# A change to a kernel

A Trainium2 kernel in Tile. Each change is traced through the code before it is run; then its result is given, and at the end why.

## The inputs

From the reference program:

~~~python
kernel_name = 'mk_macaron_d1_jaxref_r8_cac156'
_drawn_inputs = setup_inputs
def setup_inputs(seed: int=0):
    np.random.seed(seed)
    _w = jnp.asarray
    def _L0_attn_setup():
        import jax, jax.numpy as jnp
        import numpy as np
        B, M, D, H, K, V = (4, 256, 128, 16, 64, 64)
        key = jax.random.key(seed)
        ks = jax.random.split(key, 5)
        return {'x': jax.random.normal(ks[0], (B, M, D), dtype=jnp.float32), 'P_q': jax.random.normal(ks[1], (H, D, K), dtype=jnp.float32) * 0.02, 'P_k': jax.random.normal(ks[2], (H, D, K), dtype=jnp.float32) * 0.02, 'P_v': jax.random.normal(ks[3], (H, D, V), dtype=jnp.float32) * 0.02, 'P_o': jax.random.normal(ks[4], (H, D, V), dtype=jnp.float32) * 0.02}
    _L0_attn_in = _L0_attn_setup()
    def _L0_ffn_setup():
        import jax, jax.numpy as jnp
        import numpy as np
        B, S, H = (2, 256, 128)
        E, F, K = (64, 64, 8)
        G, TG = (8, 4)
        SCALE = 2.5
        F_SH = 64
        def _gate(x, gate_w, gate_bias):
            scores = jax.nn.sigmoid(x @ gate_w.T)
            sc = scores + gate_bias[None, :]
            T = x.shape[0]
            group_scores = jax.lax.top_k(sc.reshape(T, G, E // G), 2)[0].sum(-1)
            _, gidx = jax.lax.top_k(group_scores, TG)
            gmask = jnp.zeros((T, G), sc.dtype).at[jnp.arange(T)[:, None], gidx].set(1.0)
            smask = jnp.repeat(gmask, E // G, axis=1)
            masked = jnp.where(smask > 0, sc, -jnp.inf)
            _, tidx = jax.lax.top_k(masked, K)
            tw = jnp.take_along_axis(scores, tidx, axis=1)
            tw = tw / (tw.sum(-1, keepdims=True) + 1e-20)
            return (tidx, tw * SCALE)
        key = jax.random.key(seed)
        ks = jax.random.split(key, 9)
        def w(k, shape, fan_in):
            return jax.random.normal(k, shape, jnp.float32) / np.float32(np.sqrt(fan_in))
        return {'hidden_states': jax.random.normal(ks[0], (B, S, H), jnp.float32), 'gate_w': w(ks[1], (E, H), H), 'gate_bias': jax.random.normal(ks[2], (E,), jnp.float32) * 0.01, 'We_gate': w(ks[3], (E, H, F), H), 'We_up': w(ks[4], (E, H, F), H), 'We_down': w(ks[5], (E, F, H), F), 'Ws_gate': w(ks[6], (H, F_SH), H), 'Ws_up': w(ks[7], (H, F_SH), H), 'Ws_down': w(ks[8], (F_SH, H), F_SH)}
    _L0_ffn_in = _L0_ffn_setup()
    _d = {'L0_attn_x': _L0_attn_in['x'], 'L0_attn_P_q': _L0_attn_in['P_q'], 'L0_attn_P_k': _L0_attn_in['P_k'], 'L0_attn_P_v': _L0_attn_in['P_v'], 'L0_attn_P_o': _L0_attn_in['P_o'], 'L0_ffn_gate_w': _L0_ffn_in['gate_w'], 'L0_ffn_gate_bias': _L0_ffn_in['gate_bias'], 'L0_ffn_We_gate': _L0_ffn_in['We_gate'], 'L0_ffn_We_up': _L0_ffn_in['We_up'], 'L0_ffn_We_down': _L0_ffn_in['We_down'], 'L0_ffn_Ws_gate': _L0_ffn_in['Ws_gate'], 'L0_ffn_Ws_up': _L0_ffn_in['Ws_up'], 'L0_ffn_Ws_down': _L0_ffn_in['Ws_down']}
    _x0 = _d['L0_attn_x']
    _d['L0_attn_x'] = jax.random.normal(jax.random.fold_in(jax.random.key(seed), 1), (16, 256, 128), dtype=_x0.dtype)
    del _x0
    return _d
def setup_inputs(seed=0):
    import zlib
    import numpy as np
    out = dict(_drawn_inputs(seed))
    spreads = {}
    factors = {'L0_attn_P_q': 6.67, 'L0_attn_P_k': 8.0}
    for name, (base, spread) in spreads.items():
        noise = np.random.default_rng([zlib.crc32(name.encode()), seed]).standard_normal(out[name].shape)
        drawn = base * np.exp(spread * noise) if base else spread * noise
        out[name] = jnp.asarray(drawn.astype(out[name].dtype))
    for name, factor in factors.items():
        out[name] = (out[name] * factor).astype(out[name].dtype)
    return out
~~~

## The kernel

This version passes the check below. Parts that the changes do not touch are left out, as marked.

~~~python
from contextlib import ExitStack
import concourse.bass as bass
import concourse.tile as tile
from concourse import mybir
from concourse.bass import ds
from concourse.bass_types import dram_disjoint_views
from concourse.masks import make_identity
from concourse._compat import with_exitstack
F32 = mybir.dt.float32
F16 = mybir.dt.float16
BF16 = mybir.dt.bfloat16
I32 = mybir.dt.int32
AF = mybir.ActivationFunctionType
ALU = mybir.AluOpType
AX = mybir.AxisListType
ENG = mybir.EngineType
PSUM = bass.MemoryType.PSUM
P = 128
D = 128
B = 16
H = 16
NE = 64
G = 8
EPG = 8
# ... lines 25 to 35 stand in the diff
    tc: tile.TileContext,
    x_in: bass.AP,
    P_q: bass.AP,
    P_k: bass.AP,
    P_v: bass.AP,
    P_o: bass.AP,
    gate_w: bass.AP,
    gate_bias: bass.AP,
    We_gate: bass.AP,
    We_up: bass.AP,
    We_down: bass.AP,
    Ws_gate: bass.AP,
    Ws_up: bass.AP,
    Ws_down: bass.AP,
    out: bass.AP,
# ... lines 51 to 56 stand in the diff
    ps = ctx.enter_context(tc.tile_pool(name="ps", bufs=2, space=PSUM))
    def pst(tag, shape, dt=F32, bufs=2):
        return ps.tile(shape, dt, tag=tag, name="ps" + tag, bufs=bufs)
    def psA(shape, dt=F32):
        return pst("A", shape, dt, 2)
    def psB(shape, dt=F32):
        return pst("B", shape, dt, 2)
    def psC(shape, dt=F32):
        return pst("C", shape, dt, 2)
    def psD(shape, dt=F32):
# ... lines 67 to 79 stand in the diff
                if g is None:
                    more = False
# ... lines 82 to 88 stand in the diff
    for q in range(4):
        nc.sync.dma_start(out=X[:, q * 8 : q * 8 + 8, :], in_=xv[:, q * 8 : q * 8 + 8, :])
    idf = const.tile([P, P], F32, name="idf")
    make_identity(nc, idf)
    id16 = const.tile([P, P], F16, name="id16")
    V.tensor_copy(id16, idf)
    idb = const.tile([P, P], BF16, name="idb")
    V.tensor_copy(idb, idf)
    zer = wk.tile([P, P], F32, tag="yl", name="zer", bufs=2)
    GP.memset(zer, 0.0)
    cmf = wk.tile([P, P], F32, tag="xn", name="cmf", bufs=3)
    GP.affine_select(cmf, zer, pattern=[[-1, P]], compare_op=ALU.is_ge, fill=-BIG, base=0, channel_multiplier=1)
    cmask = const.tile([P, P], BF16, name="cmask")
    V.tensor_copy(cmask, cmf)
    onef = wk.tile([P, P], F32, tag="xn", name="onef", bufs=3)
    GP.memset(onef, 1.0)
    ones16 = const.tile([P, P], F16, name="ones16")
    V.tensor_copy(ones16, onef)
    trf = wk.tile([P, P], F32, tag="xn", name="trf", bufs=3)
    GP.affine_select(trf, onef, pattern=[[1, P]], compare_op=ALU.is_gt, fill=0.0, base=0, channel_multiplier=-1)
    tri16 = const.tile([P, P], F16, name="tri16")
# ... lines 110 to 124 stand in the diff
    def split(dst_h, dst_l, src, scale=WS):
        S.activation(dst_h, src, AF.Copy, scale=scale)
        V.scalar_tensor_tensor(dst_l, src, scale, dst_h, ALU.mult, ALU.subtract)
    gwf = const.tile([NE, D], F32, name="gwf")
    nc.sync.dma_start(out=gwf, in_=gate_w)
    gw = const.tile([P, 2, NE], F16, name="gw")
    pt = psD([P, 512])
    PE.transpose(pt[:, :NE], gwf, idf[:NE, :NE])
    split(gw[:, 0, :], gw[:, 1, :], pt[:, :NE])
    def load_ffn_weights():
        for o, w in ((OG, We_gate), (OU, We_up)):
            wv = w.rearrange("(g e) d f -> d g e f", g=G)
            for g in range(G):
                st = wk.tile([P, 512], F32, tag="yg", name="wst", bufs=2)
                nc.sync.dma_start(out=st.rearrange("p (e f) -> p e f", e=EPG), in_=wv[:, g])
                split(WA[:, g, o : o + 512], WA[:, g, o + 512 : o + 1024], st)
        wv = We_down.rearrange("(g c t) f d -> (t f) g c d", g=G, c=4)
        wv = We_down.rearrange("(g c t) f d -> t f g c d", g=G, c=4)
        for g in range(G):
            st = wk.tile([P, 512], F32, tag="yg", name="wst", bufs=2)
            for t in range(2):
                nc.sync.dma_start(out=st[t * 64 : t * 64 + 64, :].rearrange("p (c d) -> p c d", c=4), in_=wv[t, :, g])
            st4 = st.rearrange("p (c d) -> p c d", c=4)
            split(WAd[:, g, :, 0, :], WAd[:, g, :, 1, :], st4)
        st = wk.tile([P, 512], F32, tag="yg", name="wst", bufs=2)
        nc.sync.dma_start(out=st[:, 0:64], in_=Ws_gate)
        nc.sync.dma_start(out=st[:, 64:128], in_=Ws_up)
        nc.sync.dma_start(out=st[0:64, 128:256], in_=Ws_down)
        nc.sync.dma_start(out=st[64:128, 128:256], in_=Ws_down)
        split(wsg[:, 0, :], wsg[:, 1, :], st[:, 0:128])
        split(wsd[:, 0, :], wsd[:, 1, :], st[:, 128:256])
    wsg = const.tile([P, 2, 128], F16, name="wsg")
    wsd = const.tile([P, 2, 128], F16, name="wsd")
    wq = const.tile([P, 2, 1024], F16, name="wq")
    wkk = const.tile([P, 2, 1024], F16, name="wkk")
    wv_ = const.tile([P, 2, 1024], F16, name="wv_")
    wo = const.tile([P, 2, 8, 128], F16, name="wo")
    def load_attn_weights():
        for dst, w, sc in ((wq, P_q, WS), (wkk, P_k, WS), (wv_, P_v, 64.0)):
            wv = w.rearrange("h d k -> d h k")
            for q in range(2):
                st = wk.tile([P, 512], F32, tag="yg", name="wst", bufs=2)
                nc.sync.dma_start(out=st.rearrange("p (h k) -> p h k", h=8), in_=wv[:, q * 8 : q * 8 + 8, :])
                split(dst[:, 0, q * 512 : q * 512 + 512], dst[:, 1, q * 512 : q * 512 + 512], st, sc)
        wv = P_o.rearrange("h d v -> d h v")
        for q in range(2):
            st = wk.tile([P, 512], F32, tag="yg", name="wst", bufs=2)
            nc.sync.dma_start(out=st.rearrange("p (h k) -> p h k", h=8), in_=wv[:, q * 8 : q * 8 + 8, :])
            pt = psD([P, 512])
            for j in range(4):
# ... lines 175 to 186 stand in the diff
        V.tensor_scalar(yi.bitcast(I32), v.bitcast(I32), 1, None, ALU.logical_shift_right)
        V.tensor_scalar(rs.bitcast(I32), yi.bitcast(I32), -1.0, float(0x5F3759DF), ALU.mult, ALU.add)
        for _ in range(3):
            V.tensor_mul(a, rs, rs)
            V.scalar_tensor_tensor(b, a, -0.5, v, ALU.mult, ALU.mult)
            V.scalar_tensor_tensor(rs, b, 1.5, rs, ALU.add, ALU.mult)
        return mv, rs
    def normalize(t, mv, rs, h, l):
        xn = wk.tile([P, D], F32, tag="xn", name="xn", bufs=3)
# ... lines 196 to 209 stand in the diff
            for i in range(4):
                for k in range(2):
                    PE.transpose(pt[:, i, k, :], r16[:, q * 4 + i, k * 128 : k * 128 + 128], id16)
            S.copy(xT, pt)
            pl = psD([P, 4, NE])
            for i in range(4):
# ... lines 216 to 222 stand in the diff
                PE.matmul(pg[:, i, :], xT[:, i, 1, :], wsg[:, 0, :], start=False, stop=False)
                PE.matmul(pg[:, i, :], xT[:, i, 0, :], wsg[:, 1, :], start=False, stop=True)
            s = wk.tile([P, 4, 64], F32, tag="ss", name="ss")
            S.activation(s, pg[:, :, 0:64], AF.Silu, scale=1.0 / WS)
            hm = wk.tile([P, 4, 64], F32, tag="sh", name="sh")
            V.tensor_mul(hm, pg[:, :, 64:128], s)
            ph = psC([P, 2, 128])
            for j in range(2):
                PE.transpose(ph[:, j, :], hm[:, 2 * j : 2 * j + 2, :].rearrange("p a b -> p (a b)"), idf)
            hh = wk.tile([P, 2, 128], F16, tag="shh", name="shh")
            hl = wk.tile([P, 2, 128], F16, tag="shl", name="shl")
            S.copy(hh, ph)
            V.tensor_sub(hl, ph, hh)
            pys = [psB([P, 2, 128]) for _ in range(2)]
            for i in range(4):
                r0 = 64 * (i % 2)
                py = pys[i % 2]
                a, b = hh[r0 : r0 + 64, i // 2, :], hl[r0 : r0 + 64, i // 2, :]
                PE.matmul(py[:, i // 2, :], a, wsd[r0 : r0 + 64, 0, :], start=True, stop=False)
                PE.matmul(py[:, i // 2, :], b, wsd[r0 : r0 + 64, 0, :], start=False, stop=False)
                PE.matmul(py[:, i // 2, :], a, wsd[r0 : r0 + 64, 1, :], start=False, stop=True)
# ... lines 244 to 255 stand in the diff
        V.tensor_tensor(mn, sc[:, :, 0:4], sc[:, :, 4:8], ALU.min)
        mq = rt.tile([P, 4, N, 2], F32, tag="r0", name="mq")
        m2, n2, l2 = mq[:, 0], mq[:, 1], mq[:, 2]
        V.tensor_tensor(m2, mx[:, :, 0:2], mx[:, :, 2:4], ALU.max)
        V.tensor_tensor(n2, mx[:, :, 0:2], mx[:, :, 2:4], ALU.min)
        V.tensor_tensor(l2, mn[:, :, 0:2], mn[:, :, 2:4], ALU.max)
        V.tensor_tensor(l2, l2, n2, ALU.max)
        m1 = rt.tile([P, N], F32, tag="r8", name="m1")
        n1 = rt.tile([P, N], F32, tag="r9", name="n1")
        V.tensor_tensor(m1, m2[:, :, 0], m2[:, :, 1], ALU.max)
        V.tensor_tensor(n1, m2[:, :, 0], m2[:, :, 1], ALU.min)
# ... lines 267 to 301 stand in the diff
            V.tensor_tensor(cum[:, t + 1, :], cum[:, t, :], sel[:, t, :], ALU.add)
        pr = psD([P, (CT + 1) * G])
        PE.matmul(pr[:, : CT * G], ones16, cum[:, :CT, :].rearrange("p t g -> p (t g)"), start=True, stop=False)
        PE.matmul(pr[:, : CT * G], tri16, sel.rearrange("p t g -> p (t g)"), start=False, stop=True)
        PE.matmul(pr[:, CT * G :], ones16, cum[:, CT, :], start=True, stop=True)
# ... lines 307 to 318 stand in the diff
        sl = rt.tile([P, CT, G], F32, tag="r24", name="sl")
        V.tensor_tensor(sl, rank[:, :CT, :], base.unsqueeze(1).to_broadcast([P, CT, G]), ALU.add)
        V.tensor_tensor(sl, sl, sel, ALU.mult)
        s8 = rt.tile([P, CT, G], F32, tag="r25", name="s8")
        for t in range(CT):
# ... lines 324 to 330 stand in the diff
        tgs = rt.tile([P, ST], F32, tag="r27", name="tgs")
        V.tensor_reduce(tgs, tgf, AX.X, ALU.add)
# ... lines 333 to 338 stand in the diff
                    out=XV[c][t * 4 + k],
                    out_offset=bass.IndirectOffsetOnAxis(ap=ix[:, t, k : k + 1], axis=0),
# ... lines 341 to 347 stand in the diff
            _, v = nc.values_load_multi_w_load_instructions(
                gid[0:1, t4 : t4 + 4], engines=[e], min_val=0, max_val=G - 1,
                skip_runtime_bounds_check_because="a group's index by construction")
# ... lines 351 to 424 stand in the diff
                    out=yg[:, k, :],
                    out_offset=None,
# ... lines 427 to 448 stand in the diff
            for i in range(2):
                PE.transpose(pt[:, 2 * k + i, :], xa[:, k, i, :], id16)
        xT = wk.tile([P, 2, 256], F16, tag="xTa", name="xTa")
        S.copy(xT.rearrange("p a b -> p (a b)"), pt.rearrange("p a b -> p (a b)"))
        vh = vones[b % 2]
        vl = wk.tile([P, 2, H, 64], F16, tag="vl", name="vl")
        def values(n, j):
            pv = psE([P, 8, 64])
            pvf = pv.rearrange("p a b -> p (a b)")
            xh, xl = xT[:, 0, n * 128 : n * 128 + 128], xT[:, 1, n * 128 : n * 128 + 128]
            js = slice(j * 512, j * 512 + 512)
            PE.matmul(pvf, xh, wv_[:, 0, js], start=True, stop=False)
# ... lines 461 to 463 left out
            S.copy(a, pv)
            V.tensor_sub(vl[:, n, j * 8 : j * 8 + 8, :], pv, a)
        ob = [wk.tile([P, H, 64], F32, tag="ob", name="ob", bufs=3) for _ in range(2)]
        def heads(hp):
            if hp % 4 == 0:
                for n in range(2):
                    values(n, hp // 4)
            pq = psA([P, 2, 256])
            for k, w in enumerate((wq, wkk)):
                hs = slice(hp * 128, hp * 128 + 128)
                PE.matmul(pq[:, k, :], w[:, 0, hs], xT[:, 0, :], start=True, stop=False)
                PE.matmul(pq[:, k, :], w[:, 0, hs], xT[:, 1, :], start=False, stop=False)
                PE.matmul(pq[:, k, :], w[:, 1, hs], xT[:, 0, :], start=False, stop=True)
            qh = wk.tile([P, 2, 256], F16, tag="hh", name="qh", bufs=3)
            ql = wk.tile([P, 2, 256], F16, tag="hl", name="ql", bufs=3)
            S.copy(qh, pq)
            V.tensor_sub(ql, pq, qh)
            yield
            prs = []
            for j in range(2):
                r = slice(64 * j, 64 * j + 64)
                pl = psB([P, 384])
                for m in range(2):
                    o = pl[:, 0:128] if m == 0 else pl[:, 128:384]
                    ms, ns = slice(m * 128, m * 128 + 128), slice(0, 128 + m * 128)
                    PE.matmul(o, qh[r, 0, ms], qh[r, 1, ns], start=True, stop=False)
                    PE.matmul(o, qh[r, 0, ms], ql[r, 1, ns], start=False, stop=False)
                    PE.matmul(o, ql[r, 0, ms], qh[r, 1, ns], start=False, stop=False)
                    PE.matmul(pl[:, 2 * m * 128 : 2 * m * 128 + 128], idb, cmask, start=False, stop=True)
                mx = wk.tile([P, 2], F32, tag="mx", name="mx", bufs=4)
                V.tensor_reduce(mx[:, 0:1], pl[:, 0:128], AX.X, ALU.max)
                V.tensor_reduce(mx[:, 1:2], pl[:, 128:384], AX.X, ALU.max)
                nb = wk.tile([P, 2], F32, tag="nb", name="nb", bufs=4)
                V.tensor_scalar(nb, mx, -QS, None, ALU.mult)
                pr = wk.tile([P, 384], F32, tag="s", name="pr", bufs=3)
                S.activation(pr[:, 0:128], pl[:, 0:128], AF.Exp, bias=nb[:, 0:1], scale=QS)
                S.activation(pr[:, 128:384], pl[:, 128:384], AF.Exp, bias=nb[:, 1:2], scale=QS)
                prs.append(pr)
            yield
            phs = []
            for j in range(2):
                pT = psC([P, 384])
                for k in range(3):
                    PE.transpose(pT[:, k * 128 : k * 128 + 128], prs[j][:, k * 128 : k * 128 + 128], idf)
                ph = wk.tile([P, 384], F16, tag="ph", name="ph", bufs=4)
                pL = wk.tile([P, 384], F16, tag="pL", name="pL", bufs=4)
                S.copy(ph, pT)
                V.tensor_sub(pL, pT, ph)
                phs.append((ph, pL))
            yield
            po = psD([P, 2, 2, 65])
            for j in range(2):
                h = hp * 2 + j
                ph, pL = phs[j]
                for m in range(2):
                    for n in range(m + 1):
                        cs = slice((m + n) * 128, (m + n) * 128 + 128)
                        PE.matmul(po[:, m, j, :], ph[:, cs], vh[:, n, h, :], start=n == 0, stop=False)
                        PE.matmul(po[:, m, j, 0:64], ph[:, cs], vl[:, n, h, :], start=False, stop=False)
# ... lines 523 to 525 left out
            for m in range(2):
                V.tensor_tensor(ob[m][:, hp * 2 : hp * 2 + 2, :], po[:, m, :, 0:64], rc[:, m].unsqueeze(2).to_broadcast([P, 2, 64]), ALU.mult)
        def project(m):
            obm = ob[m].rearrange("p a b -> p (a b)")
            oh = wk.tile([P, 8, 128], F16, tag="xr", name="oh", bufs=3)
            ol = wk.tile([P, 8, 128], F16, tag="ys", name="ol", bufs=3)
            yield
            yield
            yield
            for q in range(2):
                pt = psC([P, 4, 128])
                for k in range(4):
                    PE.transpose(pt[:, k, :], obm[:, (q * 4 + k) * 128 : (q * 4 + k) * 128 + 128], idf)
                S.copy(oh[:, q * 4 : q * 4 + 4, :], pt)
                V.tensor_sub(ol[:, q * 4 : q * 4 + 4, :], pt, oh[:, q * 4 : q * 4 + 4, :])
            yield
            py = psE([P, 128])
            for k in range(8):
                PE.matmul(py, oh[:, k, :], wo[:, 0, k, :], start=k == 0, stop=False)
                PE.matmul(py, oh[:, k, :], wo[:, 1, k, :], start=False, stop=False)
                PE.matmul(py, ol[:, k, :], wo[:, 0, k, :], start=False, stop=k == 7)
            xs = X[:, 2 * b + m, :]
            V.scalar_tensor_tensor(xs, py, 1.0 / 4096.0, xs, ALU.mult, ALU.add)
        for hp in range(H // 2):
# ... lines 550 to 573 stand in the diff
def kernel(**inputs):
    import numpy as _np
    import concourse.bacc as _bacc
    import concourse.tile as _tile
    from concourse import mybir as _mybir
    from concourse.bass_utils import run_bass_kernel_spmd as _run
    nc = _bacc.Bacc("TRN2", target_bir_lowering=False, num_devices=1)
    arrays, args = {}, []
    for name in _INS:
        a = _np.ascontiguousarray(inputs[name])
        arrays[f"in_{name}_dram"] = a
        args.append(nc.dram_tensor(f"in_{name}_dram", a.shape, _mybir.dt.from_np(a.dtype), kind="ExternalInput").ap())
    for i, (shape, dtype) in enumerate(_OUTS):
        dt = _mybir.dt.from_np(_np.dtype(dtype))
        args.append(nc.dram_tensor(f"out_{i}_dram", shape, dt, kind="ExternalOutput").ap())
# ... lines 589 to 591 left out
    got = tuple(r.results[0][f"out_{i}_dram"] for i in range(len(_OUTS)))
    return got[0]
~~~

## The check

Each version is built for the chip and then run in the instruction-level simulator with its race detector on. The run must end, and the outputs must be finite and agree with the reference within bounds. A version can fail by a data race, a semaphore race, a deadlock, NaN or inf, wrong values, a read of memory that it has not written, or a refusal by the build. The simulator fills memory that was never written with NaN and refuses most reads of bytes that still belong to an earlier tile. Tile gives a tile its slot at its first write; tiles of one tag take their slots in the order in which the code first writes them, while other ready work may be reordered; a deadlock over slots is found when the kernel is built.

## Change 1, to the kernel above

~~~diff
--- before.py
+++ after.py
@@ -25,11 +25,15 @@
 SCALE = 2.5
 EPS = 1e-5
 NT = 32
-NCHUNK = 2
-CT = NT // NCHUNK
-ST = 4 * CT + 7
+CHUNKS = (16, 16)
+NCHUNK = len(CHUNKS)
+START = tuple(sum(CHUNKS[:c]) for c in range(NCHUNK))
+CTM = max(CHUNKS)
+STM = 4 * CTM + 7
 WS = 16.0
 BIG = 1.0e30
+LAG = 3
+RATE = 2
 @with_exitstack
 def kernel_body(
     ctx: ExitStack,
@@ -51,6 +55,7 @@
 ):
     nc = tc.nc
     V, S, PE, GP = nc.vector, nc.scalar, nc.tensor, nc.gpsimd
+    HENG = V
     const = ctx.enter_context(tc.tile_pool(name="const", bufs=1))
     wk = ctx.enter_context(tc.tile_pool(name="wk", bufs=2))
     rt = ctx.enter_context(tc.tile_pool(name="rt", bufs=1))
@@ -67,13 +72,23 @@
         return pst("D", shape, dt, 1)
     def psE(shape, dt=F32):
         return pst("E", shape, dt, 1)
+    bg = []
+    def tick(n=1):
+        while n and bg:
+            if next(bg[0], bg) is bg:
+                bg.pop(0)
+            else:
+                n -= 1
+    def drain():
+        while bg:
+            tick()
     def pipe(items):
         live = []
         items = iter(items)
         more = True
         while more or live:
             for g in list(live):
-                if next(g, self_end) is self_end:
+                if next(g, live) is live:
                     live.remove(g)
             if more:
                 g = next(items, None)
@@ -82,7 +97,7 @@
                 else:
                     next(g)
                     live.append(g)
-    self_end = object()
+            tick()
     X = const.tile([P, NT, D], F32, name="X")
     xv = x_in.rearrange("b (c p) d -> p (b c) d", p=P)
     ov = out.rearrange("b (c p) d -> p (b c) d", p=P)
@@ -110,15 +125,15 @@
     V.tensor_copy(tri16, trf)
     biasb = const.tile([P, NE], F32, name="biasb")
     nc.sync.dma_start(out=biasb, in_=gate_bias.rearrange("(a e) -> a e", a=1).to_broadcast([P, NE]))
-    th128 = const.tile([P, G, CT], F32, name="th128")
-    GP.iota(th128, pattern=[[0, G], [128, CT]], base=0, channel_multiplier=0, allow_small_or_imprecise_dtypes=True)
-    XS = [nc.dram_tensor(f"xslots{c}", (ST * P, 192), F32, kind="Internal").ap() for c in range(NCHUNK)]
-    YS = [nc.dram_tensor(f"yslots{c}", (ST * P, D), F32, kind="Internal").ap() for c in range(NCHUNK)]
+    th128 = const.tile([P, G, CTM], F32, name="th128")
+    GP.iota(th128, pattern=[[0, G], [128, CTM]], base=0, channel_multiplier=0, allow_small_or_imprecise_dtypes=True)
+    XS = [nc.dram_tensor(f"xslots{c}", ((4 * CHUNKS[c] + 7) * P, 192), F32, kind="Internal").ap() for c in range(NCHUNK)]
+    YS = [nc.dram_tensor(f"yslots{c}", ((4 * CHUNKS[c] + 7) * P, D), F32, kind="Internal").ap() for c in range(NCHUNK)]
     zrow = const.tile([P, 192], F32, name="zrow")
     GP.memset(zrow, 0.0)
     for c in range(NCHUNK):
-        nc.scalar.dma_start(out=XS[c].rearrange("(p a) b -> p a b", p=P), in_=zrow.unsqueeze(1).to_broadcast([P, ST, 192]))
-    XV = {c: dram_disjoint_views(XS[c][:, :], CT * 4) for c in range(NCHUNK)}
+        nc.scalar.dma_start(out=XS[c].rearrange("(p a) b -> p a b", p=P), in_=zrow.unsqueeze(1).to_broadcast([P, 4 * CHUNKS[c] + 7, 192]))
+    XV = {c: dram_disjoint_views(XS[c][:, :], CHUNKS[c] * 4) for c in range(NCHUNK)}
     OG, OU, OD = 0, 1024, 2048
     WA = const.tile([P, G, 3072], F16, name="WA")
     WAd = WA[:, :, OD : OD + 1024].rearrange("p g (c t d) -> p g c t d", c=4, t=2)
@@ -175,12 +190,12 @@
                 PE.transpose(pt[:, j * 128 : j * 128 + 128], st[:, j * 128 : j * 128 + 128], idf)
             split(wo[:, 0, q * 4 : q * 4 + 4, :].rearrange("p a b -> p (a b)"), wo[:, 1, q * 4 : q * 4 + 4, :].rearrange("p a b -> p (a b)"), pt, 64.0)
     def ln_stats(t0, n, tag):
-        st = wk.tile([P, n, 6], F32, tag=tag + "b", name="bn", bufs=1)
+        st = wk.tile([P, n, 6], F32, tag="lb", name="bn", bufs=1)
         mv = wk.tile([P, n, 2], F32, tag=tag + "m", name="mv", bufs=2)
         for i in range(n):
             V.bn_stats(st[:, i, :], X[:, t0 + i, :])
             V.bn_aggr(mv[:, i, :], st[:, i, :])
-        w = wk.tile([P, 4, n], F32, tag=tag + "w", name="lw", bufs=1)
+        w = wk.tile([P, 4, n], F32, tag="lw", name="lw", bufs=1)
         rs = wk.tile([P, n], F32, tag=tag + "r", name="rs", bufs=2)
         v, yi, a, b = (w[:, k, :] for k in range(4))
         V.tensor_scalar(v, mv[:, :, 1], EPS, None, ALU.add)
@@ -196,14 +211,12 @@
         V.tensor_scalar(xn, X[:, t, :], mv[:, 0:1], rs, ALU.subtract, ALU.mult)
         S.copy(h, xn)
         V.tensor_sub(l, xn, h)
-    def route(c, f):
-        t0 = c * CT
-        rows = rt.tile([P, CT, 192], F32, tag="rows", name="rows", bufs=1)
-        r16 = rows[:, :, 0:128].bitcast(F16)
-        th = rt.tile([P, CT, NE], F32, tag="r0", name="th")
-        mv, rs = ln_stats(t0, CT, "lf")
-        for q in range(CT // 4):
+    def route_part(t0, ho, HT, rows, r16, mv, rs, sel_all):
+        th = rt.tile([P, HT, NE], F32, tag="r0", name="th")
+        for q in range(ho // 4, (ho + HT) // 4):
             for i in range(q * 4, q * 4 + 4):
+                if i % 2 == 0:
+                    yield
                 normalize(t0 + i, mv[:, i, :], rs[:, i : i + 1], r16[:, i, 0:128], r16[:, i, 128:256])
             xT = wk.tile([P, 4, 2, 128], F16, tag="t1", name="xTr", bufs=2)
             pt = psD([P, 4, 2, 128], F16)
@@ -216,7 +229,8 @@
                 PE.matmul(pl[:, i, :], xT[:, i, 0, :], gw[:, 0, :], start=True, stop=False)
                 PE.matmul(pl[:, i, :], xT[:, i, 1, :], gw[:, 0, :], start=False, stop=False)
                 PE.matmul(pl[:, i, :], xT[:, i, 0, :], gw[:, 1, :], start=False, stop=True)
-            S.activation(th[:, q * 4 : q * 4 + 4, :], pl, AF.Tanh, scale=0.5 / WS)
+            S.activation(th[:, q * 4 - ho : q * 4 + 4 - ho, :], pl, AF.Tanh, scale=0.5 / WS)
+            yield
             pg = psA([P, 4, 128])
             for i in range(4):
                 PE.matmul(pg[:, i, :], xT[:, i, 0, :], wsg[:, 0, :], start=True, stop=False)
@@ -244,12 +258,13 @@
             for k in range(2):
                 xs = X[:, t0 + q * 4 + k : t0 + q * 4 + 4 : 2, :]
                 V.scalar_tensor_tensor(xs, pys[k], 0.5 / (WS * WS), xs, ALU.mult, ALU.add)
-        sg = rt.tile([P, CT, NE], F32, tag="r1", name="sg")
+        sg = rt.tile([P, HT, NE], F32, tag="r1", name="sg")
         V.tensor_scalar(sg, th, 0.5, 0.5, ALU.mult, ALU.add)
-        sc = rt.tile([P, CT * G, EPG], F32, tag="r2", name="sc")
-        sc3 = sc.rearrange("p (t g) e -> p t (g e)", t=CT)
-        V.tensor_tensor(sc3, sg, biasb.unsqueeze(1).to_broadcast([P, CT, NE]), ALU.add)
-        N = CT * G
+        sc = rt.tile([P, HT * G, EPG], F32, tag="r2", name="sc")
+        sc3 = sc.rearrange("p (t g) e -> p t (g e)", t=HT)
+        V.tensor_tensor(sc3, sg, biasb.unsqueeze(1).to_broadcast([P, HT, NE]), ALU.add)
+        yield
+        N = HT * G
         mm = rt.tile([P, 2, N, 4], F32, tag="r17", name="mm")
         mx, mn = mm[:, 0], mm[:, 1]
         V.tensor_tensor(mx, sc[:, :, 0:4], sc[:, :, 4:8], ALU.max)
@@ -267,35 +282,51 @@
         l1 = rt.tile([P, N], F32, tag="r10", name="l1")
         V.tensor_tensor(l1, l2[:, :, 0], l2[:, :, 1], ALU.max)
         V.tensor_tensor(l1, l1, n1, ALU.max)
-        gs = rt.tile([P, CT, G], F32, tag="r11", name="gs")
+        gs = rt.tile([P, HT, G], F32, tag="r11", name="gs")
         V.tensor_tensor(gs.rearrange("p t g -> p (t g)"), m1, l1, ALU.add)
-        g8 = rt.tile([P, CT, G], F32, tag="r12", name="g8")
-        for t in range(CT):
+        yield
+        g8 = rt.tile([P, HT, G], F32, tag="r12", name="g8")
+        for t in range(HT):
             V.max(g8[:, t, :], gs[:, t, :])
         V.memset(g8[:, :, 4:8], -2.0 * BIG)
-        gr = rt.tile([P, CT, G], F32, tag="r13", name="gr")
-        for t in range(CT):
+        gr = rt.tile([P, HT, G], F32, tag="r13", name="gr")
+        for t in range(HT):
             V.match_replace(gr[:, t, :], g8[:, t, :], gs[:, t, :], -BIG)
+        yield
         gbig = rt.tile([P, N], F32, tag="r14", name="gbig")
-        sel = rt.tile([P, CT, G], F16, tag="r15", name="sel")
+        sel = sel_all[:, ho : ho + HT, :]
         grf = gr.rearrange("p t g -> p (t g)")
         V.tensor_scalar(sel.rearrange("p t g -> p (t g)"), grf, -0.5 * BIG, None, ALU.is_lt)
         V.tensor_scalar(gbig, sel.rearrange("p t g -> p (t g)"), 2.0 * BIG, -BIG, ALU.mult, ALU.add)
         mk = rt.tile([P, N, EPG], F32, tag="r0", name="mk")
         V.tensor_tensor(mk, sc, gbig.unsqueeze(2).to_broadcast([P, N, EPG]), ALU.min)
-        mk3 = mk.rearrange("p (t g) e -> p t (g e)", t=CT)
-        e8 = rt.tile([P, CT, 8], F32, tag="r16", name="e8")
-        mr = rt.tile([P, CT, NE], F32, tag="r17", name="mr")
-        for t in range(CT):
+        mk3 = mk.rearrange("p (t g) e -> p t (g e)", t=HT)
+        yield
+        e8 = rt.tile([P, HT, 8], F32, tag="r16", name="e8")
+        mr = rt.tile([P, HT, NE], F32, tag="r17", name="mr")
+        for t in range(HT):
             V.max(e8[:, t, :], mk3[:, t, :])
             V.match_replace(mr[:, t, :], e8[:, t, :], mk3[:, t, :], -2.0 * BIG)
+            if t % 4 == 3:
+                yield
+        yield
         V.scalar_tensor_tensor(mr, mr, -1.5 * BIG, sg, ALU.is_lt, ALU.mult)
-        ws = rt.tile([P, CT], F32, tag="r18", name="ws")
+        ws = rt.tile([P, HT], F32, tag="r18", name="ws")
         V.tensor_reduce(ws, mr, AX.X, ALU.add)
         V.tensor_scalar(ws, ws, 1e-20, None, ALU.add)
         V.reciprocal(ws, ws)
         V.tensor_scalar(ws, ws, SCALE, None, ALU.mult)
-        V.tensor_tensor(rows[:, :, 128:192], mr, ws.unsqueeze(2).to_broadcast([P, CT, NE]), ALU.mult)
+        V.tensor_tensor(rows[:, ho : ho + HT, 128:192], mr, ws.unsqueeze(2).to_broadcast([P, HT, NE]), ALU.mult)
+    def route(c, f, res):
+        t0, CT = START[c], CHUNKS[c]
+        ST = 4 * CT + 7
+        rows = rt.tile([P, CT, 192], F32, tag="rows", name="rows", bufs=1)
+        r16 = rows[:, :, 0:128].bitcast(F16)
+        mv, rs = ln_stats(t0, CT, "lf")
+        sel = rt.tile([P, CT, G], F16, tag="r15", name="sel")
+        for ho in range(0, CT, 8):
+            yield from route_part(t0, ho, min(8, CT - ho), rows, r16, mv, rs, sel)
+        yield
         cum = rt.tile([P, CT + 1, G], F16, tag="r19", name="cum")
         V.memset(cum[:, 0, :], 0.0)
         for t in range(CT):
@@ -307,12 +338,13 @@
         rank = rt.tile([P, CT + 1, G], F32, tag="r20", name="rank")
         S.copy(rank.rearrange("p t g -> p (t g)"), pr)
         tg = rt.tile([P, G, CT], F32, tag="r21", name="tg")
-        V.tensor_tensor(tg, rank[:, CT, :].unsqueeze(2).to_broadcast([P, G, CT]), th128, ALU.is_gt)
+        V.tensor_tensor(tg, rank[:, CT, :].unsqueeze(2).to_broadcast([P, G, CT]), th128[:, :, :CT], ALU.is_gt)
         end = rt.tile([P, 4, G], F32, tag="r22", name="end")
         V.tensor_reduce(end[:, 0, :], tg, AX.X, ALU.add)
         for k, d in enumerate((1, 2, 4)):
             V.tensor_copy(end[:, k + 1, :d], end[:, k, :d])
             V.tensor_tensor(end[:, k + 1, d:], end[:, k, d:], end[:, k, : G - d], ALU.add)
+        yield
         base = rt.tile([P, G], F32, tag="r23", name="base")
         V.memset(base[:, 0:1], 1.0)
         V.tensor_scalar(base[:, 1:G], end[:, 3, 0 : G - 1], 128.0, 1.0, ALU.mult, ALU.add)
@@ -324,7 +356,7 @@
             V.max(s8[:, t, :], sl[:, t, :])
         ix = rt.tile([P, CT, 4], I32, tag="ix", name="ix", bufs=2)
         V.tensor_scalar(ix, s8[:, :, 0:4], -1.0, None, ALU.add)
-        iotile = rt.tile([P, ST, G - 1], F32, tag="r17", name="iotile")
+        iotile = rt.tile([P, ST, G - 1], F32, tag="r1", name="iotile")
         GP.iota(iotile, pattern=[[1, ST], [0, G - 1]], base=0, channel_multiplier=0, allow_small_or_imprecise_dtypes=True)
         tgf = rt.tile([P, ST, G - 1], F32, tag="r2", name="tgf")
         V.tensor_tensor(tgf, iotile, end[:, 3, 0 : G - 1].unsqueeze(1).to_broadcast([P, ST, G - 1]), ALU.is_ge)
@@ -333,6 +365,8 @@
         gid = rt.tile([P, ST + 1], I32, tag="gid", name="gid", bufs=2)
         V.memset(gid[:, ST:], 0)
         V.tensor_copy(gid[:, :ST], tgs)
+        res.extend((ix, gid))
+        yield
         for t in range(CT):
             for k in range(4):
                 GP.indirect_dma_start(
@@ -341,7 +375,7 @@
                     in_=rows[:, t, :],
                     in_offset=None,
                 )
-        return ix, gid
+                yield
     def load_ids(gid, t4):
         got = []
         for e in (ENG.PE, ENG.SP):
@@ -351,74 +385,94 @@
             got.append(v)
         return got
     marks = []
-    def experts(c, gid):
+    def experts(c, gid, rate):
+        ST = 4 * CHUNKS[c] + 7
         xsv = XS[c].rearrange("(t p) w -> p t w", p=P)
         ysv = YS[c].rearrange("(t p) w -> p t w", p=P)
-        def item(t4, i, n, gv, xr, cw, ys, mk):
-            g = gv[i]
-            def W(o, w):
-                return WA[:, ds(g, 1), o : o + w].rearrange("p a b -> p (a b)")
+        st = {}
+        def load(t):
+            i = t % 4
+            if i == 0:
+                n = min(4, ST - t)
+                with ExitStack() as es:
+                    if marks:
+                        for m in marks:
+                            es.enter_context(tc.issue_after(m))
+                    gv, gs_ = load_ids(gid, t)
+                xr = wk.tile([P, 4, 128], F32, tag="xr", name="xr", bufs=3)
+                dm = nc.sync.dma_start(out=xr[:, :n, :], in_=xsv[:, t : t + n, 0:128])
+                cw = wk.tile([P, 4, EPG], F32, tag="cw", name="cw", bufs=3)
+                for k in range(n):
+                    nc.sync.dma_start(out=cw[:, k, :], in_=xsv[:, t + k, ds(gs_[k] * EPG + 128, EPG)])
+                ys = wk.tile([P, 4, 128], F32, tag="ys", name="ys", bufs=3)
+                st["blk", t // 4] = (gv, xr, cw, ys)
+                marks[:] = [None, getattr(dm, "ins", dm)]
+            gv, xr, cw, ys = st["blk", t // 4]
             xb = xr[:, i, :].bitcast(F16)
             tp = psD([P, 2, 128], F16)
             for k in range(2):
-                mk[0] = PE.transpose(tp[:, k, :], xb[:, k * 128 : k * 128 + 128], id16)
+                m = PE.transpose(tp[:, k, :], xb[:, k * 128 : k * 128 + 128], id16)
+            if i == 0:
+                marks[0] = getattr(m, "ins", m)
             xT = wk.tile([P, 2, 128], F16, tag="xT", name="xT", bufs=3)
             S.copy(xT, tp)
-            yield
+            st["x", t] = xT
+        def W(t, o, w):
+            return WA[:, ds(st["blk", t // 4][0][t % 4], 1), o : o + w].rearrange("p a b -> p (a b)")
+        def gate_up(t):
+            xT = st.pop(("x", t))
+            cw = st["blk", t // 4][2]
             pg = psA([P, 512])
             pu = psB([P, 512])
             for o, pp in ((OG, pg), (OU, pu)):
-                PE.matmul(pp, xT[:, 0, :], W(o, 512), start=True, stop=False)
-                PE.matmul(pp, xT[:, 0, :], W(o + 512, 512), start=False, stop=False)
-                PE.matmul(pp, xT[:, 1, :], W(o, 512), start=False, stop=True)
+                PE.matmul(pp, xT[:, 0, :], W(t, o, 512), start=True, stop=False)
+                PE.matmul(pp, xT[:, 0, :], W(t, o + 512, 512), start=False, stop=False)
+                PE.matmul(pp, xT[:, 1, :], W(t, o, 512), start=False, stop=True)
             s = wk.tile([P, 512], F32, tag="s", name="s", bufs=3)
             S.activation(s, pg, AF.Silu, scale=1.0 / WS)
             t1 = wk.tile([P, EPG, 64], F32, tag="t1", name="t1", bufs=2)
             V.tensor_mul(t1.rearrange("p a b -> p (a b)"), pu, s)
-            h = wk.tile([P, EPG, 64], F32, tag="h", name="h", bufs=2)
-            V.tensor_tensor(h, t1, cw[:, i, :].unsqueeze(2).to_broadcast([P, EPG, 64]), ALU.mult)
-            hf = h.rearrange("p a b -> p (a b)")
-            yield
-            ph = psC([P, 4, 128])
+            h = wk.tile([P, EPG, 64], F32, tag="h", name="h", bufs=3)
+            HENG.tensor_tensor(h, t1, cw[:, t % 4, :].unsqueeze(2).to_broadcast([P, EPG, 64]), ALU.mult)
+            st["h", t] = h.rearrange("p a b -> p (a b)")
+        def down(t, u):
+            if u >= 0:
+                hh, hl = st.pop(("hT", u))
+                py = psE([P, 256])
+                for k in range(4):
+                    PE.matmul(py, hh[:, k, :], W(u, OD + k * 256, 256), start=k == 0, stop=False)
+            if t < ST:
+                hf = st.pop(("h", t))
+                ph = psC([P, 4, 128])
             for k in range(4):
-                PE.transpose(ph[:, k, :], hf[:, k * 128 : k * 128 + 128], idf)
-            hh = wk.tile([P, 4, 128], F16, tag="hh", name="hh", bufs=3)
-            hl = wk.tile([P, 4, 128], F16, tag="hl", name="hl", bufs=3)
-            S.copy(hh, ph)
-            V.tensor_sub(hl, ph, hh)
-            yield
-            py = psE([P, 256])
-            for k in range(4):
-                PE.matmul(py, hh[:, k, :], W(OD + k * 256, 256), start=k == 0, stop=False)
-            for k in range(4):
-                mk[1] = PE.matmul(py[:, 0:128], hl[:, k, :], W(OD + k * 256, 128), start=False, stop=k == 3)
-            yl = wk.tile([P, 128], F32, tag="yl", name="yl", bufs=2)
-            S.copy(yl, py[:, 128:256])
-            V.tensor_add(ys[:, i, :], py[:, 0:128], yl)
-            if i == n - 1:
-                nc.sync.dma_start(out=ysv[:, t4 : t4 + n, :], in_=ys[:, :n, :])
-        def items():
-            for t4 in range(0, ST, 4):
-                n = min(4, ST - t4)
-                with ExitStack() as es:
-                    if marks:
-                        for m in marks[-1]:
-                            es.enter_context(tc.issue_after(m))
-                    gv, gs_ = load_ids(gid, t4)
-                xr = wk.tile([P, 4, 128], F32, tag="xr", name="xr", bufs=3)
-                dm = nc.sync.dma_start(out=xr[:, :n, :], in_=xsv[:, t4 : t4 + n, 0:128])
-                cw = wk.tile([P, 4, EPG], F32, tag="cw", name="cw", bufs=3)
-                for i in range(n):
-                    nc.sync.dma_start(out=cw[:, i, :], in_=xsv[:, t4 + i, ds(gs_[i] * EPG + 128, EPG)])
-                ys = wk.tile([P, 4, 128], F32, tag="ys", name="ys", bufs=3)
-                mk = [None, None]
-                for i in range(n):
-                    yield item(t4, i, n, gv, xr, cw, ys, mk)
-                    if i == 0:
-                        marks.append([getattr(m, "ins", m) for m in (mk[0], dm)])
-        pipe(items())
+                if t < ST:
+                    PE.transpose(ph[:, k, :], hf[:, k * 128 : k * 128 + 128], idf)
+                if u >= 0:
+                    PE.matmul(py[:, 0:128], hl[:, k, :], W(u, OD + k * 256, 128), start=False, stop=k == 3)
+            if t < ST:
+                hh = wk.tile([P, 4, 128], F16, tag="hh", name="hh", bufs=3)
+                hl = wk.tile([P, 4, 128], F16, tag="hl", name="hl", bufs=3)
+                S.copy(hh, ph)
+                V.tensor_sub(hl, ph, hh)
+                st["hT", t] = (hh, hl)
+            if u >= 0:
+                ys = st["blk", u // 4][3]
+                yl = wk.tile([P, 128], F32, tag="yl", name="yl", bufs=2)
+                S.copy(yl, py[:, 128:256])
+                V.tensor_add(ys[:, u % 4, :], py[:, 0:128], yl)
+                if u % 4 == 3 or u == ST - 1:
+                    t4 = u // 4 * 4
+                    nc.sync.dma_start(out=ysv[:, t4 : u + 1, :], in_=ys[:, : u + 1 - t4, :])
+        for i in range(ST + LAG + 1):
+            if 1 <= i <= ST:
+                gate_up(i - 1)
+            if LAG <= i:
+                down(i - LAG, i - LAG - 1)
+            if i < ST:
+                load(i)
+            tick(rate)
     def combine(c, ix, last):
-        for t in range(CT):
+        for t in range(CHUNKS[c]):
             yg = wk.tile([P, 4, 128], F32, tag="yg", name="yg", bufs=2)
             for k in range(4):
                 GP.indirect_dma_start(
@@ -427,22 +481,23 @@
                     in_=YS[c][:, :],
                     in_offset=bass.IndirectOffsetOnAxis(ap=ix[:, t, k : k + 1], axis=0),
                 )
+                yield
             V.tensor_add(yg[:, 0:2, :], yg[:, 0:2, :], yg[:, 2:4, :])
             V.tensor_add(yg[:, 0, :], yg[:, 0, :], yg[:, 1, :])
-            xs = X[:, c * CT + t, :]
+            xs = X[:, START[c] + t, :]
             V.scalar_tensor_tensor(xs, yg[:, 0, :], 0.5 / (WS * WS), xs, ALU.mult, ALU.add)
             if last:
-                nc.sync.dma_start(out=ov[:, c * CT + t, :], in_=xs)
+                nc.sync.dma_start(out=ov[:, START[c] + t, :], in_=xs)
     vones = []
     for i in range(2):
         vt = const.tile([P, 2, H, 65], F16, name=f"vh{i}")
         V.memset(vt[:, :, :, 64:65], 1.0)
         vones.append(vt)
     QS = 1.0 / (8.0 * WS * WS)
-    def attention(b, mv, rs):
+    def attention(b, q, mv, rs):
         xa = wk.tile([P, 2, 2, 128], F16, tag="xa", name="xa")
         for i in range(2):
-            j = 2 * (b % 4) + i
+            j = 2 * q + i
             normalize(2 * b + i, mv[:, j, :], rs[:, j : j + 1], xa[:, 0, i, :], xa[:, 1, i, :])
         pt = psE([P, 4, 128], F16)
         for k in range(2):
@@ -550,24 +605,45 @@
             yield heads(hp)
         for m in range(2):
             yield project(m)
+    last = NCHUNK - 1
+    r1 = [[] for _ in CHUNKS]
+    r2 = [[] for _ in CHUNKS]
+    bg.append(route(0, 0, r1[0]))
+    tick(10)
     load_ffn_weights()
-    r1 = [route(c, 0) for c in range(NCHUNK)]
-    load_attn_weights()
+    drain()
     for c in range(NCHUNK):
-        experts(c, r1[c][1])
-        combine(c, r1[c][0], False)
-    r2 = []
+        if c < last:
+            bg.append(route(c + 1, 0, r1[c + 1]))
+        if c > 0:
+            bg.append(combine(c - 1, r1[c - 1][0], False))
+        experts(c, r1[c][1], RATE)
+        if c < last:
+            drain()
+        if c == 0:
+            load_attn_weights()
+    bg.append(combine(last, r1[last][0], False))
     for c in range(NCHUNK):
+        if c > 0:
+            bg.append(route(c - 1, 1, r2[c - 1]))
         def batches():
-            for b in range(c * CT // 2, (c + 1) * CT // 2):
+            b0 = START[c] // 2
+            nb = CHUNKS[c] // 2
+            for b in range(nb):
                 if b % 4 == 0:
-                    lna = ln_stats(2 * b, 8, "la")
-                yield from attention(b, *lna)
+                    lna = ln_stats(START[c] + 2 * b, min(8, CHUNKS[c] - 2 * b), "la")
+                yield from attention(b0 + b, b % 4, *lna)
         pipe(batches())
-        r2.append(route(c, 1))
+        drain()
+    bg.append(route(last, 1, r2[last]))
     for c in range(NCHUNK):
-        experts(c, r2[c][1])
-        combine(c, r2[c][0], True)
+        if c > 0:
+            bg.append(combine(c - 1, r2[c - 1][0], True))
+        experts(c, r2[c][1], RATE)
+        if c == last - 1:
+            drain()
+    bg.append(combine(last, r2[last][0], True))
+    drain()
 _INS = ['L0_attn_x', 'L0_attn_P_q', 'L0_attn_P_k', 'L0_attn_P_v', 'L0_attn_P_o', 'L0_ffn_gate_w', 'L0_ffn_gate_bias',
         'L0_ffn_We_gate', 'L0_ffn_We_up', 'L0_ffn_We_down', 'L0_ffn_Ws_gate', 'L0_ffn_Ws_up', 'L0_ffn_Ws_down']
 _OUTS = [((16, 256, 128), 'float32')]
~~~

### Trace

1. Inventory, in diff order.
 - Constants: `CHUNKS = (16, 16)`, START (0, 16), CTM 16, STM 71, LAG 3, RATE 2. `HENG = V`.
 - `bg`, `tick`, `drain` are added, and `pipe` calls `tick()` once per trip.
 - th128 is sized by `CTM`; the DRAM slots and the zero fill (71 slots each) and the views (`CHUNKS[c] * 4`) are sized per chunk.
 - `ln_stats`: tags "lb" and "lw" are now shared.
 - `route` becomes a generator over `route_part` halves of HT=8. The rt tags r0, r1, r2, r8 to r14 and r16 to r18 shrink, `sel` (r15) is one full tile, and `iotile` moves from r17 to r1.
 - `experts` is rewritten as a loop over load, gate_up and down. Tag "h" gets 3 buffers.
 - `combine` yields. `attention` takes `q`.
 - The driver is reordered: route 0 is queued and ticked before the weight load, and the other routes and combines run in the background.

2. Index values. `NCHUNK = 2` and `4 * 16 + 7 = 71` equal the old sizes, and `th128[:, :, :CT]` covers all 16. Batches: b0 is 0 or 8 and nb is 8. `b % 4` gives q 0 to 3, so `j = 2 * q + i` spans 0 to 7 of the 8 statistics. Unchanged in value.

3. `tick`. `if next(bg[0], bg) is bg` pops a finished generator. Otherwise `n -= 1`, so `tick(10)` resumes the front generator ten times, or until it ends.

4. PSUM across yields. Does a one-buffer tile stay live over a tick?
 - In `route_part`, `pt = psD` is copied to xT, then `pl = psD` is read by the Tanh, and only then comes `yield`. `pg`, `ph` and `pys` are all consumed before the next yield.
 - In `experts`, `tick(rate)` comes after load, gate_up and down, each of which drains its own A, B, C, D and E tiles.
 - In attention, `po`, `pq`, `pl` and `pT` are read before the yields that are visible. Some lines after the `po` matmuls are left out.
 - The printed lines leave no cycle over banks: A, B and C take 2 each, D and E take 1 each, 8 in all.

5. Expert loop trips.
 - i=0: load(0).
 - i=1: gate_up(0), load(1).
 - i=3: gate_up(2) makes h of 2 while h of 0 and 1 are live, which is three buffers of `bufs=3`. Then down(0, -1) pops h 0, and `u >= 0` is false, so neither py nor W is touched.
 - i=4: gate_up(3), down(1, 0), which reads hT 0 and writes hT 1.
 - i=71: gate_up(70), down(68, 67), no load.
 - i=74: down(71, 70). `t < ST` is false, py uses hT 70, and `u == ST - 1` stores `ysv[:, 68:71]`.
 - range(75) ends there, and every slot is stored.
 - Block tiles: at i=8 block 2 is loaded while ys of block 0 was last used at u=3 (i=7). Three buffers suffice.

6. The rt tags.
 - r0 goes th, mq, mk. th is last read by `sg`, and mq by the m, n and l results before mk.
 - r17 goes mm, then mr. mm is finished before mr.
 - r1 goes sg, then `iotile`: 71·7·4 = 1988 bytes against 8·64·4 = 2048. sg is last read by the mr multiply, before `iotile`.
 - r2 goes sc, then tgf, and sc is last read at mk.
 - Closed by program order.

7. Which weights does the background route need, and are they written when it is ticked? The driver now runs `bg.append(route(0, 0, r1[0]))`, `tick(10)`, `load_ffn_weights()`, `drain()`. Resumptions of route(0):
 - First: `rows` is allocated and `ln_stats` runs. `route_part` enters q=0, i=0, and stops at the yield under `if i % 2 == 0`.
 - Second: normalize tiles 0 and 1, stop at i=2.
 - Third: normalize tiles 2 and 3, transposes, `pl` matmuls with `gw`, Tanh, stop at the new `yield`. `gw` was written by the top-level `split(gw[:, 0, :], ...)`, so this part is sound.
 - Fourth: `pg = psA(...)`, then matmuls with `xT[:, i, 0, :]` against `wsg[:, 0, :]` and `wsg[:, 1, :]`.

8. Who writes `wsg`? The tile is made by `wsg = const.tile([P, 2, 128], F16, name="wsg")`, which writes nothing. The only write printed is `split(wsg[:, 0, :], wsg[:, 1, :], st[:, 0:128])`, inside `load_ffn_weights`. That function is first called after `tick(10)`, while the fourth of the ten resumptions already reads the tile. The same resumption continues without a yield to `py` with `wsd[r0 : r0 + 64, 0, :]`, and `wsd` too is written only in `load_ffn_weights`.

9. Could the scheduler put the load first? Dependencies follow traced order. The matmuls are traced before the write, so the later split is a write after a read, which orders it behind the matmuls. No edge makes the read wait for data. The old driver called `load_ffn_weights()` before `route`, which supplied exactly that order. Ten ticks also pass q=1: its two normalize yields and its Tanh yield are resumptions 4, 5 and 6, and resumption 7 reads wsg again. This is certain on every schedule.

10. Remaining driver.
 - experts(0) gives 75·2 = 150 ticks to route(1), and the following `drain()` completes it, so `r1[1][1]` exists.
 - experts(1) gives 150 ticks to combine(0), which needs 64. X tiles 0 to 15 are therefore updated before attention on chunk 0.
 - combine(1) runs beside attention on tiles 0 to 15 and is drained before chunk 1. route(0, 1) then reads 0 to 15 while attention changes 16 to 31.
 - `ix` and `gid` with two buffers each hold: the first pair is done before the third is written.
 - `load_attn_weights` follows a drain and precedes any use.

11. Weighing. Slots, banks, indices and loop ends hold. The early `tick(10)` makes route(0) consume `wsg` and `wsd` before anything writes them. The simulator's memory there is NaN, so NaN would enter X through the shared-expert add if the read itself were let through. The unwritten read is met first, so the forecast is a failure by reading memory that was never written.

Verdict before the run: it reads memory that it has not written, or goes out of bounds (chance of passing: 3 in 100).

### Result

The version read memory that it had not written, or went out of bounds.

~~~text
RuntimeError: Attempt to read data for sbuf tensor wsg_113 (id: 23) accessed memory that's uninitialized
~~~

## Trying a fix

Steps 7 to 9 found this fault: the message's `wsg_113` is `wsg`, read by route 0 within `tick(10)` before `load_ffn_weights()` writes it, and `wsd` has the same slip. A repair must trace both writes before route 0 first reads the tiles; splitting off the shared loads keeps the early routing.

~~~diff
--- before.py
+++ after.py
@@ -162,4 +162,5 @@
             st4 = st.rearrange("p (c d) -> p c d", c=4)
             split(WAd[:, g, :, 0, :], WAd[:, g, :, 1, :], st4)
+    def load_shared_weights():
         st = wk.tile([P, 512], F32, tag="yg", name="wst", bufs=2)
         nc.sync.dma_start(out=st[:, 0:64], in_=Ws_gate)
@@ -610,4 +611,5 @@
     r2 = [[] for _ in CHUNKS]
     bg.append(route(0, 0, r1[0]))
+    load_shared_weights()
     tick(10)
     load_ffn_weights()
~~~

Both shared tiles are now written before any resumption reads them, and `WA` is first read by `experts`, after the full load. The ten ticks otherwise use `gw`, `biasb`, `X` and tiles of their own. No tile or buffer is added; the staging tile only comes earlier in the order of tag "yg". The remaining risk is a fault in the rewritten expert loop or background order that the early stop hid; the printed buffer counts and order speak against it. Chance of passing: 88 in 100.

The patched version passed the check.

The pass confirms that both shared tiles are filled before their first reader and that no hidden fault of the expert loop or the background order trips this check; the patched version was not run on a chip. The patch cures the fault. It gives up only tracing the shared load behind the ten ticks, while the larger `WA` load stays after them. Another place for the call would be before the append. The try's list of what the ten ticks use is short by two: they also read `id16` and `idf` in their transposes, and both are written near the start of the kernel.

## Why change 1 failed

The deciding rule is that a tile's data must be written in traced order before its reader. It comes from the code and the way Tile tracks dependencies: a write traced later becomes a write after a read and cannot feed that read. Before the change, `load_ffn_weights()` stood ahead of every `route`. A chip would be harmed too: the matmuls would take whatever bytes SBUF held, and the product is added into X.

The trace in hindsight. Steps 7 and 8 decided it, by counting resumptions up to the first read of `wsg` and finding its only writer behind `tick(10)`.

Step 10 is imprecise in "the following `drain()` completes it". route(1) yields 13 times per half, so 26, plus 3, plus 64 for the scatters, 93 in all. It therefore ends inside the 150 ticks, and the drain finds nothing left. The conclusion that `r1[1][1]` exists stands.

The attention part of step 4 rests partly on left-out lines, as it says. The failing run stopped before it could test the read of `wsd` or the later phases; the patched version ran through them and passed.

To carry over. When a producer is turned into a generator that is ticked ahead of a load function, count its resumptions and list every tile they read. For each tile, find a write that is traced before that read, in the generator itself or ahead of the tick, since allocating a `const` tile writes nothing.
